# A change to a kernel

A Trainium2 kernel in raw Bass. Each change is traced through the code before it is run; then its result is given, and at the end why.

## The inputs

The reference program's inputs, by name, type and shape:

~~~text
x: float32 [625, 768]
src: int32 [10000]
dst: int32 [10000]
edge_type_4: int32 [10000]
L0_gnn_W1: float32 [4, 768, 768]
L0_gnn_root1: float32 [768, 768]
L0_gnn_b1: float32 [768]
L0_gnn_W2: float32 [4, 768, 768]
L0_gnn_root2: float32 [768, 768]
L0_gnn_b2: float32 [768]
L0_gnn_W3: float32 [4, 768, 768]
L0_gnn_root3: float32 [768, 768]
L0_gnn_b3: float32 [768]
L1_gnn_W1: float32 [768, 768]
L1_gnn_b1: float32 [768]
L1_gnn_W2: float32 [768, 768]
L1_gnn_b2: float32 [768]
L2_gnn_W1: float32 [768, 1024]
L2_gnn_a_src1: float32 [4, 256]
L2_gnn_a_dst1: float32 [4, 256]
L2_gnn_b1: float32 [1024]
L2_gnn_g1: float32 [1024]
L2_gnn_be1: float32 [1024]
L2_gnn_Wr1: float32 [768, 1024]
L2_gnn_br1: float32 [1024]
L2_gnn_W2: float32 [1024, 768]
L2_gnn_a_src2: float32 [1, 768]
L2_gnn_a_dst2: float32 [1, 768]
L2_gnn_b2: float32 [768]
L2_gnn_g2: float32 [768]
L2_gnn_be2: float32 [768]
L2_gnn_Wr2: float32 [1024, 768]
L2_gnn_br2: float32 [768]
L3_gnn_W1: float32 [768, 768]
L3_gnn_a_src1: float32 [8, 96]
L3_gnn_a_dst1: float32 [8, 96]
L3_gnn_b1: float32 [768]
L3_gnn_W2: float32 [768, 768]
L3_gnn_a_src2: float32 [1, 768]
L3_gnn_a_dst2: float32 [1, 768]
L3_gnn_b2: float32 [768]
~~~

## The kernel

This version passes the check below. Parts that the changes do not touch are left out, as marked.

~~~python
from contextlib import ExitStack
import concourse.bass as bass
from concourse import mybir
F32 = mybir.dt.float32
F32R = mybir.dt.float32r
BF16 = mybir.dt.bfloat16
FP16 = mybir.dt.float16
I32 = mybir.dt.int32
I16 = mybir.dt.int16
ALU = mybir.AluOpType
ACT = mybir.ActivationFunctionType
AX = mybir.AxisListType
N = 625
D = 768
E = 10000
BP = 125
NB = N // BP
KC = D // 128
HW = 384
NREL = 4
RLAYERS = 3
ET = E // BP
PAIRS = 2
BUCKETS = PAIRS * NB
BLOCK_TILES = 88
GROUP = BLOCK_TILES // 2
# ... lines 27 to 30 left out
BATCH = 8
BATCHES = ET // BATCH
DIGITS = 7
GROUP_WORDS = -(-GROUP // DIGITS)
# ... lines 35 to 37 left out
WRING = 10
OH_RING = 10
RAW = 5
# ... lines 41 to 48 left out
NC = N + 1
# ... lines 50 to 53 left out
HX = HW + 2
def gemm_chunks(k, pieces):
    return k * len(pieces)
WPITCH = HW + 2 * HEADS3
# ... lines 58 to 68 left out
        self.index = g.index + 1 if g else 0
# ... lines 70 to 150 left out
class Memory:
    def __init__(self, nc):
# ... lines 153 to 158 left out
        wh = 1536
        wl = wh + WRING * WPITCH * 4
# ... lines 161 to 172 left out
        self.wh, self.wl = self.wh_pads[:, :, 0:HW], self.wl_pads[:, :, 0:HW]
        self.raw = at("w_raw", [128, RAW, HW], F32, raw)
        self.xh = at("xT_hi", [128, KC, NX], F32R, x)
        self.xl = at("xT_lo", [128, KC, NX], F32R, x + 15072)
# ... lines 177 to 182 left out
        self.hh = at("h_hi", [128, 2, HX], F32R, h)
        self.hl = at("h_lo", [128, 2, HX], F32R, h + 3104)
# ... lines 185 to 193 left out
        self.init_cols = at("init_columns", [128, 512], BF16, ah + 47680)
        self.oh_src = at("onehot_src", [128, BLOCK_TILES, BP + 1], BF16, al)
# ... lines 196 to 214 left out
        self.word_i = edge("tile_words", [128, 3 * GROUP_WORDS + 1], I32, 3168)
# ... lines 216 to 237 left out
        self.before = at("strictly_before", [128, BP], BF16, tail + 3072)
        self.init_rows = at("init_rows", [128, BP], BF16, tail + 3328)
# ... lines 240 to 262 left out
        self.added_i = at("added_relation", [128, 1], I32, tail + 3712)
# ... lines 264 to 307 left out
def program(nc, x, src, dst, etype, weights, rgcn_bias, gcn_bias, vec, out):
    ctx = ExitStack()
    with ctx:
        nc.disable_value_cache = True
        mem = Memory(nc)
        ps = ctx.enter_context(nc.psum_tensor("psum", [128, 8 * 512], F32))
        def sem(name):
            return ctx.enter_context(nc.semaphore(name))
        consts_ready = sem("consts_ready")
# ... lines 317 to 320 left out
        edges_ready = sem("edges_ready")
        bounds_ready = sem("bounds_ready")
        key_steps = sem("key_steps")
# ... lines 324 to 329 stand in the diff
        columns_ready = sem("columns_ready")
        ranked = sem("ranked")
        same_ready = sem("same_ready")
# ... lines 333 to 338 left out
        place_ready = sem("place_ready")
        onehot_ready = sem("onehot_ready")
        onehot_used = sem("onehot_used")
        sweep_done = sem("sweep_done")
        sweep_read = sem("sweep_read")
# ... lines 344 to 347 left out
        early_root = sem("early_root")
        early_read = sem("early_read")
# ... lines 350 to 360 left out
        raw_loaded = [sem(f"raw_loaded{i}") for i in range(RAW)]
        w_hi_ready = sem("w_hi_ready")
        w_lo_ready = sem("w_lo_ready")
        w_used = sem("w_used")
# ... lines 365 to 367 left out
        xT_lo_ready = sem("xT_lo_ready")
# ... lines 369 to 390 left out
        UNITS = 2 * NB
# ... lines 392 to 396 left out
        TAIL = NC - 512
        SWEEPS = 3
        READS = NB + 2
        PER_SWEEP = NB
        MASK_HALVES = ((0, 3 * BP), (3 * BP, N))
        def bank(b, a=0, e=512, p=BP):
            return ps[0:p, b * 512 + a:b * 512 + e]
        def rows(t, m, a, e):
            return t[0:BP, m, a:e]
        def nodes(m):
            return slice(m * BP, (m + 1) * BP)
        def unit(k, m, i):
            return [(c, m) for c in range(i * (k // 2), (i + 1) * (k // 2))]
        def unit_out(t, u):
            return t[:, u[0][0]:u[-1][0] + 1, nodes(u[0][1])]
# ... lines 412 to 421 left out
        def ring_bank(u):
            return 5 + u % 2
# ... lines 424 to 430 stand in the diff
                out += [("fill", b), ("perms", b)]
                if 0 <= b - 2 < NB:
                    out.append(("turn", b - 2))
                if 0 <= b - 4 < NB:
                    out.append(("lower", b - 4))
            out += [("weights", 0, RAW), ("sorted",)]
            for s in range(SWEEPS):
                for t in range(GROUP):
# ... lines 439 to 444 stand in the diff
                        out.append(("odd", s - 1, (t - 14) // 5))
                out.append(("sweep", s))
                if s < SWEEPS - 1:
                    out.append(("root",) + roots.pop(0))
# ... lines 449 to 579 left out
        def _(sp):
# ... lines 581 to 586 left out
            def load(c, slot, first=False):
                if not first:
                    sp.wait_ge(w_lo_ready, c - RAW + 1)
# ... lines 590 to 618 left out
        def _(pool):
# ... lines 620 to 623 left out
            nc.gpsimd.memset(mem.before[:, :], 1.0).then_inc(consts_ready, 1)
            pool.wait_ge(consts_ready, 1)
            nc.gpsimd.affine_select(out=mem.ident[:, :], in_=mem.ident[:, :], compare_op=ALU.not_equal, fill=1.0,
                                    base=0, pattern=[[-1, 128]], channel_multiplier=1)
            nc.gpsimd.affine_select(out=mem.before[:, :], in_=mem.before[:, :], compare_op=ALU.is_gt, fill=0.0,
                                    base=0, pattern=[[1, BP]], channel_multiplier=-1).then_inc(consts_ready, 1)
# ... lines 630 to 638 left out
            nc.gpsimd.memset(mem.init_rows[0:2, :], -float(MIDDLE))
            nc.gpsimd.memset(mem.init_cols[0:2, :], 1.0).then_inc(consts_ready, 1)
            nc.gpsimd.iota(mem.tile_no[:, :, :], pattern=[[128 * GROUP, PAIRS], [128, GROUP_WORDS * DIGITS]], base=0,
                           channel_multiplier=0, allow_small_or_imprecise_dtypes=True)
            nc.gpsimd.memset(mem.lower[:, :, :], 128.0).then_inc(consts_ready, 1)
            pool.wait_ge(consts_ready, 4)
            nc.gpsimd.affine_select(out=mem.lower[:, :, :], in_=mem.lower[:, :, :], compare_op=ALU.is_gt, fill=0.0,
                                    base=0, pattern=[[1, BUCKETS], [-1, BUCKETS]], channel_multiplier=0
                                    ).then_inc(consts_ready, 1)
            pool.wait_ge(blocks_known, 1)
            nc.gpsimd.memset(mem.init_cols[0:1, :], float(BASE))
            nc.gpsimd.memset(mem.pick[:, :, :].bitcast(F32), 0.0)
            nc.gpsimd.memset(mem.dinv[:, :], 0.0)
            nc.gpsimd.memset(mem.oh_dst[:, :, N:NC], 1.0).then_inc(consts_ready, 1)
            keyed = [0]
            def key_step(ins):
                keyed[0] += 1
                ins.then_inc(key_steps, 1)
                pool.wait_ge(key_steps, keyed[0])
# ... lines 658 to 678 left out
            def place_tiles():
# ... lines 680 to 682 left out
                words = [mem.word_f[0:1, i * GROUP_WORDS:(i + 1) * GROUP_WORDS] for i in range(3)]
                both = mem.word_f[0:1, 0:PAIRS * GROUP_WORDS]
                pool.wait_ge(sizes_ready, 1)
                nc.gpsimd.tensor_scalar(mem.word_i[0:1, 3 * GROUP_WORDS:], swap, float(GROUP * (BP + 1)), None, ALU.mult)
# ... lines 687 to 695 left out
                place_step(nc.gpsimd.tensor_tensor(words[2], words[1], words[0], ALU.subtract))
                place_step(nc.gpsimd.tensor_scalar(words[2], words[2], swap, None, ALU.mult))
                place_step(nc.gpsimd.tensor_tensor(words[2], words[2], words[0], ALU.add))
                nc.gpsimd.tensor_scalar(mem.word_i[0:1, 0:3 * GROUP_WORDS], mem.word_f[0:1, :], 128.0, None, ALU.mult
                                        ).then_inc(place_ready, 1)
            place_tiles()
            def first_lower(a, e):
                for c in range(a, e):
                    pool.wait_ge(w_hi_ready, c + 1)
# ... lines 705 to 711 stand in the diff
                pool.wait_ge(raw_loaded[raw_slot], 16 * turn)
                pool.sem_inc(pool_turn, 1)
                nc.gpsimd.tensor_copy(mem.wh[:, slot, :], mem.raw[:, raw_slot, :]).then_inc(w_hi_ready, 1)
                pool.wait_ge(w_hi_ready, c + 1)
                nc.gpsimd.tensor_tensor(mem.wl[:, slot, :], mem.raw[:, raw_slot, :],
                                        mem.wh[:, slot, :].bitcast(F32), ALU.subtract).then_inc(w_lo_ready, 1)
            def split_loop(c0, c1):
                with pool.Fori(c0 // WRING, c1 // WRING) as i:
                    for j in range(WRING):
                        split(i * WRING + j, j, j % RAW, i * (WRING // RAW) + j // RAW + 1)
            def split_lo(c0, c1):
                for c in range(c0, c1):
                    pool.wait_ge(w_hi_ready, c + 1)
                    nc.gpsimd.tensor_tensor(mem.wl[:, c % WRING, :], mem.raw[:, c % RAW, :],
                                            mem.wh[:, c % WRING, :].bitcast(F32), ALU.subtract).then_inc(w_lo_ready, 1)
            pool.wait_ge(w_lo_ready, 2 * WRING)
            split_loop(2 * WRING, ACT_SPLITS)
# ... lines 729 to 814 left out
        def _(act):
# ... lines 816 to 821 left out
            act.wait_ge(consts_ready, 1)
# ... lines 823 to 825 left out
            def read_bank(m):
                nc.scalar.activation(mem.packed[0:BP, m, 0:512], bank(m), ACT.Copy).then_inc(sweep_read, 1)
            def read_tails(s):
                act.wait_ge(sweep_done, s + 1)
                act.wait_ge(decoded, s * PER_SWEEP)
                nc.scalar.activation(mem.packed[0:BP, 0:4, 512:NC],
                                     bank(5).rearrange("p (m n) -> p m n", m=4)[:, :, 0:TAIL], ACT.Copy
                                     ).then_inc(sweep_read, 1)
                nc.scalar.activation(mem.packed[0:BP, 4, 512:NC], bank(6, 0, TAIL), ACT.Copy).then_inc(sweep_read, 1)
            def read_odd(s, m):
                t = mem.snapped[0:BP, m % 2, :]
                act.wait_ge(sweep_read, s * READS + (m + 3 if s == SWEEPS - 1 else READS))
                nc.scalar.activation(t, mem.packed[0:BP, m, :], ACT.Copy, bias=SNAP, scale=1.0 / BASE
                                     ).then_inc(snapped, 1)
                act.wait_ge(snapped, s * NB + m + 1)
                if s < 2:
                    o = mem.cnt[0:BP, 2 * s + 1, m, :]
                else:
                    o = mem.odd[0:BP, m, :]
                nc.scalar.activation(o, t, ACT.Copy, bias=-SNAP).then_inc(odd_ready, 1)
            def root_out(f, m):
                act.wait_ge(early_root, f * NB + m + 1)
                nc.scalar.activation(mem.xn[0:BP, m, f * HW:(f + 1) * HW], bank(7, 0, HW), ACT.Copy
                                     ).then_inc(early_read, 1)
# ... lines 850 to 858 left out
            def first_split(a, e):
                for c in range(a, e):
                    act.wait_ge(raw_loaded[c % RAW], 16 * (c // RAW + 1))
                    if c >= WRING:
                        act.wait_ge(w_used, c - WRING + 1)
                    nc.scalar.activation(mem.wh[:, c % WRING, :], mem.raw[:, c % RAW, :], ACT.Copy
                                         ).then_inc(w_hi_ready, 1)
            def sources(tiles):
                act.wait_ge(negatives_ready, 1)
                at = MADE_BY_ACT.index(tiles[0])
                for i, (s, t) in enumerate(tiles):
                    n = s * GROUP + t
                    if at + i >= 4:
                        act.wait_ge(source_ready, at + i - 3)
                    nc.scalar.activation(mem.apart[:, (at + i) % 4, :], mem.iota[:, 0:BP], ACT.Abs, bias=mem.neg_src[:, n:n + 1]
                                         ).then_inc(apart_ready, 1)
                for i, (s, t) in enumerate(tiles):
                    n = s * GROUP + t
# ... lines 877 to 882 stand in the diff
                if step[0] == "turn":
                    turn_hi(0, KC, mem.xh, ACT.Copy, step[1])
                    if step[1] in (2, 4):
# ... lines 886 to 897 stand in the diff
                    read_tails(step[1])
                    for m in range(NB):
                        read_bank(m)
# ... lines 901 to 921 stand in the diff
                    nc.scalar.activation(mem.ctot[0:BP, :, :], mem.cnt[0:BP, 0, :, 0:N], ACT.Identity,
                                         bias=mem.offset[0:BP, 0:1]).then_inc(ctot_begun, 1)
# ... lines 924 to 927 left out
            def load_chunk(c):
# ... lines 929 to 931 left out
                if k == 0:
                    if n >= 2:
                        ends = [x for x, o in enumerate(PRE) if o[2] == LAYERS[o[0]].k - 1]
# ... lines 935 to 995 left out
            def split_hi(end):
                for c in range(chunks_split[0], min(end, NCHUNKS)):
                    act.wait_ge(raw_loaded[c % RAW], 16 * (c // RAW + 1))
                    act.wait_ge(w_used, c - WRING + 1)
# ... lines 1000 to 1002 left out
            def keep_row(h):
                act.wait_ge(row_sent, h + 1)
                a = row_col(Q0)
                nc.scalar.activation(kept_row(h), ps[0:BP, a:a + N], ACT.Copy, scale=1.0 - SLOPE).then_inc(row_kept, 1)
            def keep_columns(q, h):
# ... lines 1008 to 1012 left out
                nc.scalar.activation(kept_columns(h)[:, 4 * BP:N], ps[0:4, a + 512:a + 512 + BP], ACT.Copy).then_inc(cols_kept, 1)
            def keep_flat(q, h):
# ... lines 1015 to 1019 left out
                nc.scalar.activation(flat_row(h), ps[0:BP, a:a + N], ACT.Copy).then_inc(flat_kept, 1)
# ... lines 1021 to 1035 left out
            def feature_product(q, loads={}):
                n = len(q.pieces)
                for g, bank_ in enumerate(q.banks[0:NB * n]):
# ... lines 1039 to 1056 left out
                    if g == NB - 1:
                        act.wait_ge(al_turned, q.index + 1)
                        w, a = 2 * q.heads, row_col(q)
                        nc.scalar.activation(mem.al_T[0:w, 0:4 * BP], ps[0:w, a:a + 4 * BP], ACT.Copy)
                        nc.scalar.activation(mem.al_T[0:w, 4 * BP:N], ps[0:w, a + 512:a + 512 + BP], ACT.Copy).then_inc(al_copied, 1)
# ... lines 1062 to 1088 left out
            def out_scaled(q, u, dest):
                act.wait_ge(z_ready, (u if q.index == 0 else len(Q0.units) + u // 2) + 1)
# ... lines 1091 to 1097 left out
                nc.scalar.activation(dest, bank(q.out_bank(u), 0, width), ACT.Copy, scale=z).then_inc(part_read, 1)
            def turn_hi_unit(u0, k, dst_hi, n, banks):
                act.wait_ge(turned, u0 + n + 1)
                u = unit(k, n // 2, n % 2)
                nc.scalar.activation(unit_out(dst_hi, u), unit_in(turn_bank(n, banks), u), ACT.Copy).then_inc(xT_hi_ready, 1)
# ... lines 1103 to 1191 left out
            def turn_hi_x3(n):
# ... lines 1193 to 1195 left out
                nc.scalar.activation(unit_out(mem.xh, u), unit_in(X3_BANKS[n], u), ACT.Copy).then_inc(xT_hi_ready, 1)
# ... lines 1197 to 1233 left out
        def _(dve):
            steps = [0]
            def link(ins):
                steps[0] += 1
                ins.then_inc(vchain, 1)
                dve.wait_ge(vchain, steps[0])
            def turn_lo(u0, k, dst_hi, dst_lo, relu, m, banks=RING_BANKS):
                for i in range(2):
# ... lines 1242 to 1249 left out
                    ins.then_inc(xT_lo_ready, 1)
# ... lines 1251 to 1272 left out
            dve.wait_ge(consts_ready, 5)
# ... lines 1274 to 1328 left out
            def onehots(s, t):
# ... lines 1330 to 1335 left out
                nc.vector.tensor_scalar(mem.oh_dst[:, n % OH_RING, 0:N], mem.iota[:, 0:N], mem.dst_pair[:, s, t:t + 1],
                                        None, ALU.is_equal).then_inc(onehot_ready, 1)
            def decode(s, m):
                dve.wait_ge(odd_ready, s * NB + m + 1)
                v = mem.packed[0:BP, m, :]
                if s < PAIRS:
                    nc.vector.scalar_tensor_tensor(mem.cnt[0:BP, 2 * s, m, :], mem.cnt[0:BP, 2 * s + 1, m, :], -float(BASE), v,
                                                   ALU.mult, ALU.add).then_inc(decoded, 1)
                else:
                    e, o = mem.even[0:BP, m % 2, :], mem.odd[0:BP, m, :]
                    link(nc.vector.scalar_tensor_tensor(e, o, -float(BASE), v, ALU.mult, ALU.add))
                    for t, at in ((e, added[0]), (o, added[0] + 1)):
                        c = mem.cnt[0:BP, bass.ds(at, 1), m, :].rearrange("p a n -> p (a n)")
                        ins = nc.vector.scalar_tensor_tensor(c, t, 2.0 * MIDDLE, c, ALU.add, ALU.add)
                    ins.then_inc(decoded, 1)
            added = []
            def weights_lo(a, e):
                if a == WRING:
                    dve.wait_ge(w_lo_ready, WRING)
                for c in range(a, e):
                    dve.wait_ge(w_hi_ready, c + 1)
                    nc.vector.tensor_tensor(mem.wl[:, c % WRING, :], mem.raw[:, c % RAW, :],
                                            mem.wh[:, c % WRING, :].bitcast(F32), ALU.subtract).then_inc(w_lo_ready, 1)
            dve.wait_ge(iota_ready, 1)
            for step in plan:
                if step[0] == "fill":
                    fill(step[1])
                elif step[0] == "sorted":
                    sorted_edges()
                    dve.wait_ge(consts_ready, 6)
# ... lines 1366 to 1376 left out
                elif step[0] == "odd":
                    decode(*step[1:])
            def h_lo(i, m, u, scale=None):
                dve.wait_ge(h_hi_ready, i + 1)
                q, slot = span(m), i % 2
                o, p, h = mem.hl[0:q, slot, 0:HW], bank(ring_bank(u), 0, HW, q), mem.hh[0:q, slot, 0:HW].bitcast(F32)
# ... lines 1383 to 1387 left out
            dve.wait_ge(decoded, PAIRS * PER_SWEEP)
            link(nc.vector.tensor_reduce(mem.row_sum[0:BP, :], mem.cnt[0:BP, :, :, N].rearrange("p r m -> p m r"),
                                         AX.X, ALU.add))
            for j in range(2):
                ins = nc.vector.scalar_tensor_tensor(mem.flag[0:BP, j, :], mem.row_sum[0:BP, :], float(EXACT - NREL * MIDDLE),
# ... lines 1393 to 1404 stand in the diff
                    for j in range(2):
                        nc.vector.tensor_copy(t[:, :, N + j:N + j + 1], t[:, :, bass.ds(chosen[j], 1)].bitcast(F32)
                                              ).then_inc(extra_ready, 1)
            def rows_over():
                dve.wait_ge(top_done, 1)
                link(nc.vector.tensor_reduce(mem.top[0:BP, :],
                                             bank(7, 128, 128 + 2 * BP).rearrange("p (j n) -> p j n", j=2),
                                             AX.X, ALU.max))
                nc.vector.tensor_scalar(mem.top_i[0:1, 0:1], mem.top[0:1, 0:1], -1.0, 0.0, ALU.add, ALU.max)
                nc.vector.tensor_scalar(mem.differ[0:1, 1:2], mem.top[0:1, 1:2], 1.0, -1.0, ALU.max, ALU.mult)
                nc.vector.tensor_tensor(mem.differ[0:BP, 0:1], mem.top[0:BP, 0:1], mem.top[0:BP, 1:2], ALU.add)
                link(nc.vector.tensor_scalar(mem.pick[0:BP, :, BP:BP + 1], mem.node[0:BP, 0, :].unsqueeze(2),
                                             mem.top[0:BP, 0:1], None, ALU.is_equal))
                nc.vector.tensor_scalar(mem.top_i[0:1, 1:2], mem.differ[0:1, 1:2], float(N), None, ALU.add)
                link(nc.vector.tensor_scalar(mem.differ[0:BP, 0:1], mem.differ[0:BP, 0:1], float(N + 1), None,
                                             ALU.not_equal))
                nc.vector.tensor_scalar(mem.pick[0:BP, :, BP + 1:BX], mem.node[0:BP, 1, :].unsqueeze(2),
                                        mem.top[0:BP, 1:2], mem.differ[0:BP, 0:1], ALU.is_equal, ALU.mult
                                        ).then_inc(picks_ready, 1)
                link(nc.vector.tensor_scalar(mem.keep[:, :], mem.node[:, 0, 0:1], float(BP), None, ALU.is_le))
                dve.wait_ge(picks_ready, 1)
# ... lines 1426 to 1431 stand in the diff
                nc.vector.tensor_copy(mem.degs[0:BP, r, :], raw)
                link(nc.vector.tensor_scalar(mem.inv[0:BP, r, :], raw, 1.0, None, ALU.max))
# ... lines 1434 to 1448 left out
            def counts_lo(r, m):
                dve.wait_ge(adj_ready, r * NB + m + 1)
                nc.vector.scalar_tensor_tensor(mem.cnt_lo[0:BP, r % 2, m, :], mem.cnt[0:BP, r, m, :],
                                               mem.offset[0:BP, r // 2:r // 2 + 1], mem.adj[r][0:BP, m, :].bitcast(F32),
                                               ALU.add, ALU.subtract).then_inc(counts_lo_ready, 1)
# ... lines 1454 to 1484 left out
            def relation_sum(l, f, r, m):
# ... lines 1486 to 1491 left out
                elif l == 0:
                    dve.wait_ge(early_read, 2 * NB)
# ... lines 1494 to 1568 left out
            def scores_split(i):
                q = LAYERS[i]
                w, first = 2 * q.heads, q.chunk % WRING
                s = mem.sums[i][:, :, :, :].rearrange("p k s h -> p k (s h)")
                n = min(q.k, WRING - first)
# ... lines 1574 to 1581 left out
            def beside(l, f, i):
                for c in PRE_SLOTS.get((l, f, i), []):
                    score_weights(c)
                r, s = i // NB, i % NB
# ... lines 1586 to 1596 stand in the diff
                        add_counts(i // NB, i % NB)
                    if s == NB - 1:
                        over_rows(2 * r, mem.adj[r], 0, 512)
# ... lines 1600 to 1654 left out
            dve.wait_ge(xT_lo_ready, 2 * UNITS)
            extra_columns()
            for l in range(1, RLAYERS):
# ... lines 1658 to 1663 left out
                if l < RLAYERS - 1:
                    in_steps((lambda m: root_sum(l, 1, m), 0),
                             (lo(l * UNITS + UNITS, relu=True, banks=WIDE_BANKS), 1))
                    dve.wait_ge(xT_lo_ready, (l + 2) * UNITS)
# ... lines 1668 to 1674 left out
            dve.wait_ge(xT_lo_ready, T_L1)
# ... lines 1676 to 1679 left out
            def masks(n):
                m, half = n // 2, n % 2
# ... lines 1682 to 1701 left out
            for layer in range(2):
                for f in range(2):
# ... lines 1704 to 1713 left out
                    elif layer == 0:
                        in_steps((lambda m: gcn_sums(0, 1, m, mem.bias1[0:BP, 0, HW:D]), 0),
                                 (lo(T_L1, relu=True), 2))
                        dve.wait_ge(xT_lo_ready, T_L1 + UNITS)
# ... lines 1718 to 1729 left out
            def scores_begin(q):
# ... lines 1731 to 1735 left out
                dve.wait_ge(al_ready, q.index + 1)
# ... lines 1737 to 1881 left out
            def q1_stat(b, half):
                dve.wait_ge(part_read, Q1.unit0 + 2 * b + half + 1)
# ... lines 1884 to 1931 left out
            def turn_lo_x3(n):
# ... lines 1933 to 1935 left out
                nc.vector.tensor_tensor(unit_out(mem.xl, u), unit_in(X3_BANKS[n], u), unit_out(mem.xh, u).bitcast(F32),
                                        ALU.subtract).then_inc(xT_lo_ready, 1)
# ... lines 1938 to 1958 left out
            def last_half(b, half):
                dve.wait_ge(part_done, Q3.unit0 + 2 * b + half + 1)
# ... lines 1961 to 1985 left out
        def _(pe):
            def of(t):
                return lambda m, c: t[0:BP, m, c * 128:(c + 1) * 128]
            def turn(k, column, u0, m, banks=RING_BANKS):
                for i in range(2):
                    q = 2 * m + i
                    used = [p for p in range(q) if turn_bank(p, banks) == turn_bank(q, banks)]
                    if used:
                        pe.wait_ge(xT_lo_ready, u0 + used[-1] + 1)
# ... lines 1995 to 1999 left out
            def gemm_block(o, xh, xl, m, k, c, static, width, stop, owed=False, cols=nodes):
                for j in range(k):
                    if m == 0:
                        pe.wait_ge(w_lo_ready, c + (j + 1))
                    slot = (static + j) % WRING
                    h, l, wh, wl = xh[:, j, cols(m)], xl[:, j, cols(m)], mem.wh_pads[:, slot, 0:width], mem.wl_pads[:, slot, 0:width]
                    ins = nc.tensor.matmul(o, h, wl, start=(j == 0), stop=False, skip_group_check=True)
                    if owed and j == 0:
                        ins.then_inc(w_used, 1)
                    nc.tensor.matmul(o, l, wh, start=False, stop=False, skip_group_check=True)
                    ins = nc.tensor.matmul(o, h, wh, start=False, stop=stop and j == k - 1, skip_group_check=True)
                    if m == NB - 1 and j < k - 1:
                        ins.then_inc(w_used, 1)
                return ins
            def aggregate(counts, s, slot, i, after_gemm, free=None, width=HW):
                pe.wait_ge(h_lo_ready, i + 1)
                p = span(s)
                for m in range(NB):
# ... lines 2018 to 2021 left out
                    if after_gemm and m == 0:
                        ins.then_inc(w_used, 1)
                    ins = nc.tensor.matmul(o, a, mem.hh[0:p, slot, 0:width], start=False, stop=(s == NB - 1),
                                           skip_group_check=True)
# ... lines 2026 to 2032 left out
            def agg1(layer, f, s, after_gemm):
                n = f * NB + s
                i = H_L1 + layer * 2 * NB + n
                if layer == 0 and n == 0:
                    pe.wait_ge(xT_lo_ready, T_L1)
# ... lines 2038 to 2040 left out
            def count_blocks():
                pe.wait_ge(consts_ready, 2)
# ... lines 2043 to 2045 left out
                for h in range(PAIRS):
                    ins = nc.tensor.matmul(bank(1 + h, 0, NB * ET), mem.before[0:BP, :],
                                           mem.inside[0:BP, h * NB:(h + 1) * NB, :].rearrange("p b t -> p (b t)"),
                                           start=True, stop=False, skip_group_check=True)
# ... lines 2050 to 2053 left out
                for b in range(BUCKETS):
                    ins = nc.tensor.matmul(bank(1 + b // NB, b % NB * ET, (b % NB + 1) * ET),
                                           mem.col_sums[0:ET, b:b + 1].to_broadcast([ET, BP]),
                                           mem.before[0:ET, 0:ET], start=False, stop=True, skip_group_check=True)
                ins.then_inc(ranked, 1)
            def permute(b):
                pe.wait_ge(perm_ready, b + 1)
                for c in range(BATCH):
                    ins = nc.tensor.matmul(bank(0, 0, 2 * BLOCK_TILES, 128), mem.perm[0:BP, b % 2, :, c],
                                           mem.goal[0:BP, b % 2, :, :, c].rearrange("p k w -> p (k w)"),
# ... lines 2064 to 2096 stand in the diff
                v = pe.snap(place, donate=True, min_val=0, max_val=128 * (NB - 1))
# ... lines 2098 to 2107 stand in the diff
                ins.then_inc(sweep_done if t == GROUP - 1 else onehot_used, 1)
            count_blocks()
# ... lines 2110 to 2128 stand in the diff
                for j in range(2):
                    ins = nc.tensor.matmul(bank(7, 128 + j * BP, 128 + (j + 1) * BP),
# ... lines 2131 to 2136 stand in the diff
                else:
                    pe.wait_ge(over_read, n)
                over_piece(counts, n, a, e)
# ... lines 2140 to 2148 left out
            def root(l, f, m):
                u = f * HALF + H_UNITS + m
                k0 = f * (L0_CHUNKS // 2) + NREL * KC
                wait_bank(l, u)
                gemm_block(bank(ring_bank(u), 0, HW), mem.xh, mem.xl, m, KC, l * L0_CHUNKS + k0, k0, HW, True
# ... lines 2154 to 2168 left out
            def product(l, f, i):
# ... lines 2170 to 2172 left out
                if l == 1 and f == 0 and i < 2:
                    pe.wait_ge(xT_lo_ready, UNITS + 2 * (i + 1))
# ... lines 2175 to 2177 left out
                gemm_block(bank(ring_bank(u), 0, HW, span(s)), mem.xh, mem.xl, s, KC, l * L0_CHUNKS + k0, k0, HW, True,
                           owed=(i == 0 and l + f != 1), cols=nodes_x).then_inc(h_done, 1)
            def agg(l, f, i):
# ... lines 2181 to 2186 left out
                if l == 0 and f == 0 and i == 0:
                    pe.wait_ge(sweep_read, SWEEPS * READS)
                if l and f == 0 and i == 0:
                    pe.wait_ge(xT_lo_ready, (l + 1) * UNITS)
                aggregate(mem.adj[r], s, n % 2, l * H_LAYER + n, s == NB - 2,
                          l * OUT_L + f * H_UNITS + (r - 1) * NB if n or l else None, HX if l + f == 0 else HW)
# ... lines 2193 to 2200 stand in the diff
                            over(2 * r + 1, counts_of(r), 512, NC)
                    if i:
                        agg(l, f, i - 1)
                    elif l == 0 and f == 1:
# ... lines 2205 to 2220 left out
            def turn_out(l):
                def stage(m):
                    pe.wait_ge(root_read, (l - 1) * 2 * NB + NB + m + 1)
                    turn(KC, of(mem.xn), l * UNITS + UNITS, m, WIDE_BANKS)
                    if m == NB - 2:
                        pe.wait_ge(xT_lo_ready, l * UNITS + UNITS + 2)
# ... lines 2227 to 2233 left out
            def gcn_product(layer, f, s):
# ... lines 2235 to 2237 left out
                elif layer:
                    pe.wait_ge(xT_lo_ready, T_L1 + UNITS)
                else:
                    pe.wait_ge(root_read, (RLAYERS - 1) * 2 * NB - 1 + n)
                if layer == 0 and f == 0:
                    pe.wait_ge(xT_lo_ready, T_L1 - UNITS + 2 * (s + 1))
# ... lines 2244 to 2246 left out
                gemm_block(bank(ring_bank(n), 0, HW, span(s)), mem.xh, mem.xl, s, KC, c, c, HW, True,
                           owed=(layer == 0 and n == 0), cols=nodes_x).then_inc(h_done, 1)
# ... lines 2249 to 2266 left out
            def mask_row(n):
                m, half = n // 2, n % 2
# ... lines 2269 to 2289 left out
            owed = [False]
            def first_piece(q, xh, xl, u0, m):
                pe.wait_ge(xT_lo_ready, u0 + (NB + m + 1 if q.index == 3 else 2 * (m + 1)))
# ... lines 2293 to 2299 left out
                if m == 0:
                    pe.wait_ge(wa_ready, q.index + 1)
                width = HW + 2 * q.heads
                gemm_block(bank(q.banks[m], 0, width), xh, xl, m, q.k, q.chunk, q.chunk, width, True).then_inc(gemm_done, 1)
                owed[0] = m == NB - 1
            def chunk_block(q, xh, xl, piece, j, m):
# ... lines 2306 to 2308 left out
                if m == 0:
                    pe.wait_ge(w_lo_ready, c + 1)
                wh, wl = mem.wh[:, slot, 0:width], mem.wl[:, slot, 0:width]
# ... lines 2312 to 2316 left out
                if owed[0]:
                    ins.then_inc(w_used, 1)
# ... lines 2319 to 2324 left out
                elif m == NB - 1:
                    ins.then_inc(w_used, 1)
            def residual_unit(q, xh, xl, i):
# ... lines 2328 to 2331 left out
                gemm_block(bank(q.banks[g], 0, width), xh, xl, m, q.k, c, c, width, True, owed=owed[0]).then_inc(gemm_done, 1)
                owed[0] = m == NB - 1
            def turn_scores(q):
                pe.wait_ge(al_split, q.index + 1)
# ... lines 2336 to 2343 left out
            def send_row(q, h):
                if h == 0:
                    pe.wait_ge(al_copied, q.index + 1)
# ... lines 2347 to 2391 left out
            def sum_unit(q, j, u):
# ... lines 2393 to 2396 left out
                for k in range(NB):
# ... lines 2398 to 2402 left out
                    if owed[0]:
                        ins.then_inc(w_used, 1)
                        owed[0] = False
                return ins
            def sum_tile(q, j, between=None):
# ... lines 2408 to 2411 left out
                if j == 0:
                    pe.wait_ge(gemm_read, q.gemm0 + NB * len(q.pieces))
                    if q.loops:
                        pe.wait_ge(feat_biased, NB * (q.index + 1))
                if q.index == 3 and j == 0:
                    for k in range(NB):
                        pe.wait_ge(tile_ready, made_by_vector(q, 0, k))
                        for u in range(2):
                            a, width = q.units[u]
                            ins = nc.tensor.matmul(bank(q.out_bank(u), 0, width), source_tile(q, 0, k)[:, nodes(0)],
                                                   feat_flat(q, k, a, a + width), start=(k == 0), stop=(k == NB - 1),
                                                   skip_group_check=True)
# ... lines 2424 to 2629 left out
~~~

## The check

Each version is built for the chip and then run in the instruction-level simulator with its race detector on. The run must end, and the outputs must be finite and agree with the reference within bounds. A version can fail by a data race, a semaphore race, a deadlock, NaN or inf, wrong values, a read of memory that it has not written, or a refusal by the build. The simulator fills memory that was never written with NaN and refuses most reads of bytes that still belong to an earlier tile.

## Change 1, to the kernel above

~~~diff
--- before.py
+++ after.py
@@ -324,6 +324,7 @@
         keys_ready = sem("keys_ready")
         negatives_ready = sem("negatives_ready")
         apart_ready = sem("apart_ready")
+        sources_copied = sem("sources_copied")
         source_ready = sem("source_ready")
         blocks_known = sem("blocks_known")
         columns_counted = sem("columns_counted")
@@ -424,7 +425,9 @@
         ROOTS_AFTER = ((8, 17, 26, 35), (14, 24, 34), (22,))
         ACT_SOURCES = {4 * i: [(0, 4 * i + 11), (1, 4 * i + 3), (1, 4 * i + 5)] for i in range(9)}
         MADE_BY_ACT = [n for i in sorted(ACT_SOURCES) for n in ACT_SOURCES[i]]
-        WEIGHTS_AFTER = {(0, 4): (RAW, RAW + 1), (1, 10): (WRING, 15)}
+        WEIGHTS_AFTER = {(0, 4): (RAW, RAW + 1), (0, 27): (RAW + 1, WRING), (1, 10): (WRING, 12), (1, 25): (12, 15)}
+        COPY_AFTER = {(1, 15): (0, 11), (1, 25): (11, 22), (1, 36): (22, 33), (1, GROUP - 1): (33, GROUP)}
+        COPIES = [a for a, _ in COPY_AFTER.values()]
         def adjacency_plan():
             out, roots = [], [(f, m) for f in range(2) for m in range(NB)]
             for b in range(BATCHES):
@@ -439,6 +442,8 @@
                     out.append(("tile", s, t))
                     if (s, t) in WEIGHTS_AFTER:
                         out.append(("weights",) + WEIGHTS_AFTER[s, t])
+                    if (s, t) in COPY_AFTER:
+                        out.append(("copy",) + COPY_AFTER[s, t])
                     if t in ROOTS_AFTER[s]:
                         out.append(("root",) + roots.pop(0))
                     if s and t >= 14 and t % 5 == 4 and (t - 14) // 5 < NB:
@@ -705,7 +710,6 @@
                     pool.wait_ge(w_lo_ready, c)
                     nc.gpsimd.tensor_tensor(mem.wl[:, c % WRING, :], mem.raw[:, c % RAW, :],
                                             mem.wh[:, c % WRING, :].bitcast(F32), ALU.subtract).then_inc(w_lo_ready, 1)
-            first_lower(RAW + 1, WRING)
             first_lower(15, 2 * WRING)
             def split(c, slot, raw_slot, turn):
                 pool.wait_ge(w_used, c - WRING + 1)
@@ -877,6 +881,18 @@
                     act.wait_ge(apart_ready, at + i + 1)
                     nc.scalar.activation(mem.oh_src[:, n, 0:BP], mem.apart[:, (at + i) % 4, :], ACT.Relu,
                                          bias=mem.s_val[:, n:n + 1], scale=mem.neg_val[:, n:n + 1]).then_inc(source_ready, 1)
+            def copy_sources(a, e):
+                act.wait_ge(onehot_ready, GROUP + e)
+                act.wait_ge(source_ready, len(MADE_BY_ACT))
+                flat = mem.oh_src[:, :, :].rearrange("p t n -> p (t n)")
+                if not copied:
+                    act.wait_ge(sweep_done, 1)
+                    act.wait_ge(place_ready, 1)
+                    copied.append(act.value_load(mem.word_i[0:1, 3 * GROUP_WORDS:], min_val=0, max_val=GROUP * (BP + 1)))
+                nc.scalar.activation(flat[:, a * (BP + 1):e * (BP + 1)],
+                                     flat[:, bass.ds(copied[0] + a * (BP + 1), (e - a) * (BP + 1))], ACT.Copy
+                                     ).then_inc(sources_copied, 1)
+            copied = []
             FIRST_SPLITS = {(0, 4): (10, 15), (1, 0): (15, 16), (1, 4): (16, 2 * WRING)}
             last_sweep = None
             for step in plan:
@@ -886,12 +902,14 @@
                         first_split((step[1] - 2) // 2 * RAW, step[1] // 2 * RAW)
                 elif step[0] == "tile" and step[1] == 0 and step[2] in ACT_SOURCES:
                     sources(ACT_SOURCES[step[2]])
+                elif step[0] == "copy":
+                    copy_sources(*step[1:])
                 elif step[0] == "root":
                     root_out(*step[1:])
                     if step[1:] in FIRST_SPLITS:
                         first_split(*FIRST_SPLITS[step[1:]])
                     if last_sweep is not None:
-                        for m in range(2, NB):
+                        for m in range(NB):
                             read_odd(last_sweep, m)
                         last_sweep = None
                 elif step[0] == "sweep":
@@ -901,21 +919,21 @@
                         if step[1] == SWEEPS - 1 and m == 0:
                             read_odd(step[1], m)
                     if step[1] < SWEEPS - 1:
-                        read_odd(step[1], 0)
-                        read_odd(step[1], 1)
                         last_sweep = step[1]
             def counts_cast(r, m):
                 act.wait_ge(decoded, (SWEEPS - 1) * PER_SWEEP + m + 1)
                 p = span(m)
                 nc.scalar.activation(mem.adj[r][0:p, m, :], mem.cnt[0:p, r, m, :], ACT.Identity,
                                      bias=mem.offset[0:p, r // 2:r // 2 + 1]).then_inc(adj_ready, 1)
-            counts_cast(0, 0)
+            read_odd(SWEEPS - 1, 1)
             for i in range(H_LAYER):
                 h_hi(i, i % NB, i)
                 if i < 4:
-                    for m in ((1,), (2, 3), (4,), ())[i]:
+                    counts_cast(0, i)
+                    for m in ((2,), (3, 4), (), ())[i]:
                         read_odd(SWEEPS - 1, m)
-                    counts_cast(0, i + 1)
+                    if i == 3:
+                        counts_cast(0, NB - 1)
                 elif i < 4 + (NREL - 1) * NB:
                     counts_cast(1 + (i - 4) // NB, (i - 4) % NB)
                 if i == NB - 1:
@@ -1393,12 +1411,6 @@
                                                      mem.node[0:BP, j, :], ALU.is_ge, ALU.mult)
             link(ins)
             nc.vector.tensor_reduce(mem.cand[0:BP, :], mem.flag[0:BP, :, :], AX.X, ALU.max).then_inc(cand_ready, 1)
-            dve.wait_ge(sweep_done, SWEEPS)
-            for t, v in ((mem.hh, 1.0), (mem.hl, 0.0)):
-                ins = nc.vector.memset(t[:, :, HW:HX].bitcast(F32), v)
-            link(ins)
-            added.append(dve.value_load(mem.added_i[0:1, 0:1], min_val=0, max_val=2))
-            decode(SWEEPS - 1, 0)
             chosen = []
             def extra_columns():
                 for t in (mem.xh, mem.xl):
@@ -1426,6 +1438,13 @@
                 for j in range(2):
                     chosen.append(dve.value_load(mem.top_i[0:1, j:j + 1], min_val=0, max_val=N - 1))
                 extra_columns()
+            added.append(dve.value_load(mem.added_i[0:1, 0:1], min_val=0, max_val=2))
+            rows_over()
+            dve.wait_ge(sweep_done, SWEEPS)
+            for t, v in ((mem.hh, 1.0), (mem.hl, 0.0)):
+                ins = nc.vector.memset(t[:, :, HW:HX].bitcast(F32), v)
+            link(ins)
+            decode(SWEEPS - 1, 0)
             def inverse_degrees(r):
                 dve.wait_ge(out_done, (r + 1) * NB)
                 raw = ps[0:BP, 0:NB * 512].rearrange("p (m n) -> p m n", m=NB)[:, :, HW]
@@ -1586,11 +1605,9 @@
                 if l == 0 and f == 0:
                     if i < 4:
                         decode(SWEEPS - 1, i + 1)
-                    if i == 1:
-                        rows_over()
+                        counts_lo(0, i)
                     if i == 3:
-                        for m in range(NB):
-                            counts_lo(0, m)
+                        counts_lo(0, NB - 1)
                     if 4 <= i < 4 + (NREL - 1) * NB:
                         counts_lo(1 + (i - 4) // NB, (i - 4) % NB)
                     if i >= NB:
@@ -2064,33 +2081,52 @@
                                            start=(b + c == 0), stop=(b == BATCHES - 1 and c == BATCH - 1),
                                            skip_group_check=True)
                 ins.then_inc(sorted_done if b == BATCHES - 1 else perm_used, 1)
-            def early(f, m):
-                pe.wait_ge(early_read, f * NB + m)
-                gemm_block(bank(7, 0, HW), mem.xh, mem.xl, m, KC, f * KC, f * KC, HW, True, owed=(f == 1 and m == 0)
-                           ).then_inc(early_root, 1)
-            def begin_sweep(s):
-                pe.wait_ge(onehot_ready, s * GROUP + 1)
-                pe.wait_ge(consts_ready, 6)
-                if s == 0:
-                    pe.wait_ge(xT_lo_ready, UNITS)
-                for i, b in enumerate((5, 6, 0, 1, 2, 3, 4)):
-                    if s:
-                        pe.wait_ge(sweep_read, (s - 1) * READS + i + 1)
-                    w = TAIL if b == 6 else 512
-                    nc.tensor.matmul(bank(b, 0, w), mem.init_rows[0:2, :], mem.init_cols[0:2, 0:w], start=True, stop=False,
-                                     skip_group_check=True)
-            words, half = [], []
-            def load_words():
-                pe.wait_ge(place_ready, 1)
+            words = []
+            def load_words(n):
                 a = len(words)
                 words.extend(nc.values_load_multi_w_load_instructions(
-                    mem.word_i[0:1, a:a + GROUP_WORDS], engines=[mybir.EngineType.PE], min_val=0,
+                    mem.word_i[0:1, a:a + n], engines=[mybir.EngineType.PE], min_val=0,
                     max_val=512 * (8 ** DIGITS - 1) // 7)[1])
-                if len(words) == 3 * GROUP_WORDS:
-                    half.append(pe.value_load(mem.word_i[0:1, 3 * GROUP_WORDS:], min_val=0, max_val=GROUP * (BP + 1)))
+            def early(f, m, load):
+                pe.wait_ge(early_read, f * NB + m)
+                o = bank(7, 0, HW)
+                for j in range(KC):
+                    c = f * KC + j
+                    if m == 0:
+                        pe.wait_ge(w_lo_ready, c + 1)
+                    h, l, wh, wl = mem.xh[:, j, nodes(m)], mem.xl[:, j, nodes(m)], mem.wh[:, c % WRING, :], mem.wl[:, c % WRING, :]
+                    ins = nc.tensor.matmul(o, h, wl, start=(j == 0), stop=False, skip_group_check=True)
+                    if f == 1 and m == 0 and j == 0:
+                        ins.then_inc(w_used, 1)
+                    if load:
+                        load_words(2 if j == 0 else 1)
+                    nc.tensor.matmul(o, l, wh, start=False, stop=False, skip_group_check=True)
+                    ins = nc.tensor.matmul(o, h, wh, start=False, stop=(j == KC - 1), skip_group_check=True)
+                    if m == NB - 1 and j < KC - 1:
+                        ins.then_inc(w_used, 1)
+                ins.then_inc(early_root, 1)
+            def begin_bank(b):
+                w = TAIL if b == 6 else 512
+                nc.tensor.matmul(bank(b, 0, w), mem.init_rows[0:2, :], mem.init_cols[0:2, 0:w], start=True, stop=False,
+                                 skip_group_check=True)
+            def begin_first():
+                pe.wait_ge(place_ready, 1)
+                load_words(GROUP_WORDS)
+                pe.wait_ge(consts_ready, 6)
+                pe.wait_ge(xT_lo_ready, UNITS)
+                for b in (5, 6, 1, 2, 3, 4):
+                    begin_bank(b)
+                pe.wait_ge(onehot_ready, 1)
+                begin_bank(0)
+            def begin_sweep(s):
+                for i, b in enumerate((5, 6, 0, 1, 2, 3, 4)):
+                    pe.wait_ge(sweep_read, (s - 1) * READS + i + 1)
+                    begin_bank(b)
             def tile_sums(s, t):
-                if t == 0:
+                if t == 0 and s:
                     begin_sweep(s)
+                elif t == 0:
+                    begin_first()
                 n = s * GROUP + t
                 place, word, k = pe.alloc_register(f"place{n}"), words[s * GROUP_WORDS + t // DIGITS], t % DIGITS
                 pe.reg_alu(place, word >> 3 * k if k else word, 896, ALU.bitwise_and)
@@ -2098,10 +2134,9 @@
                 pe.wait_ge(onehot_ready, n + 1)
                 if (s, t) in MADE_BY_ACT:
                     pe.wait_ge(source_ready, MADE_BY_ACT.index((s, t)) + 1)
-                if s < PAIRS:
-                    sources = mem.oh_src[:, n, 0:BP]
-                else:
-                    sources = mem.oh_src[:, :, :].rearrange("p t n -> p (t n)")[:, bass.ds(half[0] + t * (BP + 1), BP)]
+                if s == PAIRS and t in COPIES:
+                    pe.wait_ge(sources_copied, COPIES.index(t) + 1)
+                sources = mem.oh_src[:, n if s < PAIRS else t, 0:BP]
                 for w, o in ((0, ps[0:BP, bass.ds(v * 4, 512)]), (512, ps[0:BP, bass.ds(v + NB * 512, TAIL)])):
                     ins = nc.tensor.matmul(o, sources, mem.oh_dst[:, n % OH_RING, w:w + 512 if w == 0 else NC],
                                            start=False, stop=(t == GROUP - 1), skip_group_check=True)
@@ -2110,19 +2145,14 @@
             for step in plan:
                 if step[0] == "perms":
                     permute(step[1])
-                    if step[1] == BATCHES - 2:
-                        load_words()
                 elif step[0] == "turn":
                     if step[1] == 0:
                         pe.wait_ge(x_loaded, 16)
                     turn(KC, of(mem.xn), 0, step[1])
                 elif step[0] == "root":
-                    early(*step[1:])
+                    early(*step[1:], step[1:] in ((0, 1), (1, 1)))
                 elif step[0] == "tile":
                     tile_sums(*step[1:])
-                    if step[1] < SWEEPS - 1 and step[2] == 20:
-                        load_words()
-            pe.wait_ge(sweep_read, (SWEEPS - 1) * READS + 2)
             def broadcast_rows():
                 pe.wait_ge(cand_ready, 1)
                 pe.wait_ge(early_read, 2 * NB)
@@ -2131,6 +2161,8 @@
                                            mem.cand[0:BP, j:j + 1].to_broadcast([BP, BP]), mem.ident[0:BP, 0:BP],
                                            start=True, stop=True)
                 ins.then_inc(top_done, 1)
+            broadcast_rows()
+            pe.wait_ge(sweep_read, (SWEEPS - 1) * READS + 2)
             def over(n, counts, a, e):
                 if n == 0:
                     pe.wait_ge(picks_ready, 1)
@@ -2193,8 +2225,6 @@
             def relations(l, f, first=0):
                 for i in range(first, H_UNITS):
                     product(l, f, i)
-                    if l == 0 and f == 0 and i == 0:
-                        broadcast_rows()
                     if l == 0 and i % NB == 0 and i + f:
                         r = (f * H_UNITS + i) // NB - 1
                         if r < NREL:
~~~

### Trace

1. Diff hunks in order.
- New semaphore `sources_copied`.
- `WEIGHTS_AFTER` gains (0,27):(6,10) and splits (10,15) into (10,12) and (12,15). `COPY_AFTER` and `COPIES` are new.
- The plan emits "copy" steps.
- Pool loses `first_lower(RAW + 1, WRING)`.
- ACT gains `copy_sources`, which reads and writes `oh_src`.
- ACT `read_odd` for sweeps 0 and 1 moves wholly after the next root.
- ACT `counts_cast(0, *)` and sweep 2 `read_odd` are re-spaced.
- DVE: `rows_over` and the `added` load move before `sweep_done`.
- DVE: `counts_lo(0, i)` runs at i=0..3, with m=4 at i=3.
- PE: `early` is unrolled around word loads, the sweep starts are reordered, sweep 2 reads static tiles, and `broadcast_rows` moves before the product loop.

2. Weight lows. DVE now makes c=0..4, 5, 6..9, 10..11 and 12..14, all incrementing `w_lo_ready` from one engine, to 15. Pool follows with `first_lower(15, 2 * WRING)`, whose `pool.wait_ge(w_lo_ready, c)` needs 15 first, so the two incrementing engines stay ordered. The wait `if a == WRING: dve.wait_ge(w_lo_ready, WRING)` needs 10, given by DVE at (0,27). SP's load of c=14 waits for 10 and c=15 for 11; both are met. Closed.

3. Does PE starve? `early(0,0)` after tile (0,8) needs 6, given at (0,4). `early(1,0)` after tile (1,14) needs 7..12, given by (1,10). Its c=10,11 need ACT's `first_split(10, 15)` after root (0,4). That split waits `w_used` 1..5, and `early(0,4)` makes five increments (j=0..4). c=15 needs 6, from f=1, m=0, j=0. c=16..19 come after root (1,4), which brings `w_used` to 11; their raw loads need `w_lo_ready` 12..15, given at (1,25). No cycle.

4. Unrolled `early`. Old slots were `(f*KC + j) % WRING`; the new `c % WRING` is the same, and widths are HW either way. For f=1 the slots are 6,7,8,9,0,1. The start, stop and increment conditions match `gemm_block`. `wait_ge(early_read, f * NB + m)` still guards bank 7.

5. Word loads. `GROUP_WORDS` = ceil(44/7) = 7. `begin_first` loads 7; `early(0,1)` loads 2+1+1+1+1+1 = 7, giving 14 after tile (0,17); `early(1,1)` after (1,24) gives 21. Sweep 1 reads words 7..13 and sweep 2 reads 14..20, so every index exists. `place_ready` was awaited before the first load.

6. `begin_first` starts banks 5,6,1,2,3,4 before `onehot_ready`. Could a reader still be in them? Banks 5 and 6 hold the transposes, covered by `xT_lo_ready` at UNITS. Banks 1 and 2 hold the ranks; PE has already passed `perm_ready` 10 in `permute(9)`, so fills that derive from the ranks have finished. Bank 0 holds the sort output and is started only after `onehot_ready` 1. Earlier users of banks 3 and 4, if any, stand in left-out lines. The Trainium skill's PSUM page makes the guard one of bank and quadrant; each visible use has one.

7. Later starts wait `(s - 1) * READS + i + 1`: bank 5 at 1, bank 6 at 2, bank 0 at 3, and so on, matching the order of `read_tails` then `read_bank`. Dropping the one-hot wait is harmless because each tile still does `pe.wait_ge(onehot_ready, n + 1)`.

8. The source copy. `swap` times 44*126 is 0 or 5544. Largest end: 5544 + 33*126 + 11*126 = 11088 = 88*126, in bounds. With 5544, chunk (0,11) reads tiles 44..54 and writes 0..10. The writers of 44..54 are covered by `onehot_ready` 55 and `source_ready` 27. PE's sweep 0 reads of 0..43 are covered by `sweep_done` 1. Sweep 1 reads only 44..87, which are not written. With 0 the copy is exactly in place. bf16 through ACT Copy is exact. Closed for races.

9. Progress of the copies. Chunk ends 11, 22, 33, 44 need `onehot_ready` 55, 66, 77, 88, placed after tiles 59, 69, 80, 87 of n. DVE makes all of those without waiting for the copy: `onehots` needs PE use nine or ten tiles back, and PE waits for `sources_copied` only at n=88 and later. PE waits 1,2,3,4 at t=0,11,22,33. No deadlock.

10. Is every byte the copy reads written? The flat range includes column BP of each tile. ACT writes `oh_src[:, n, 0:BP]` only. The DVE source lines, 1330 to 1335, and possible setup of the pad are left out. If a pad was never written, this read meets NaN. It would land only in another pad, since the offset is 0 or 44*126, and PE reads `0:BP`. The simulator could still flag it. The printed lines do not decide it; this stays the main doubt.

11. Value load on ACT: `word_i[0:1, 3 * GROUP_WORDS:]` is written by Pool before the instruction that increments `place_ready`, on the same partition and thus the same core; ACT waits 1. Closed.

12. `read_odd` shifts. After sweep 0 the next root is (0,4), immediately following; after sweep 1 it is (1,3). All five follow there, before DVE's first decode after t=14. `first_split(10, 15)` precedes them and was shown to progress. `packed` is not overwritten until `decoded` reaches s*5. Closed.

13. Sweep 2 tail. ACT: odd 0, 1, then h_hi(0), cast 0, odd 2; h_hi(1), cast 1, odds 3 and 4; h_hi(2), cast 2; h_hi(3), casts 3 and 4. DVE: decode 0; at i=0 decode 1 and lo 0; and so on to i=3 with decode 4, lo 3, lo 4. Cast 1 needs `decoded` 12, given at i=0; decode 2 at i=1 needs `odd_ready` 13, from ACT's i=0; decode 3 needs 14, from i=1; cast 4 needs 15, from DVE's i=3 decode, which needs no later ACT step. The counts of `adj_ready` match order m=0..4. `cnt_lo` is written earlier than before; its address is left out, so an overlap with `packed` or `odd` cannot be tested.

14. `rows_over` early. PE issues `broadcast_rows` after all tiles, waiting `cand_ready` and `early_read` 10, so bank 7 is free. DVE gives `cand_ready` before waiting `top_done`. Its `extra_columns` writes come after the last early GEMM, since the broadcasts follow it in PE, and the Trainium skill's TensorE page states that matmuls complete in program order. The first overflow product waits `picks_ready`. `added_i` is loaded after `decoded` 10, which implies two whole sweeps. Memsets of `hh` and `hl` still follow `sweep_done`.

15. Weighing. No certain fault appears. The riskiest new access is ACT's flat copy of `oh_src`; its ordering is closed by `act.wait_ge(onehot_ready, GROUP + e)`, `act.wait_ge(source_ready, len(MADE_BY_ACT))` and `act.wait_ge(sweep_done, 1)`, while its pad column and the address of `cnt_lo` remain unseen. The forecast is a pass, with an unwritten read as the leading alternative.

Verdict before the run: it passes the check (chance of passing: 68 in 100).

### Result

The version read memory that it had not written, or went out of bounds.

~~~text
RuntimeError: Attempt to read data for sbuf tensor onehot_src_76 (id: 33) accessed memory that's partially uninitialized
~~~

## Trying a fix

Step 10 named it: `onehot_src_76` is `oh_src`, and the flat copy in `copy_sources` also reads each tile's column `BP`, likely never written. The repair here is to copy columns `0:BP` only, so the selected start becomes a tile number, 0 or `GROUP`, instead of an element offset.

~~~diff
--- before.py
+++ after.py
@@ -689,5 +689,5 @@
                 both = mem.word_f[0:1, 0:PAIRS * GROUP_WORDS]
                 pool.wait_ge(sizes_ready, 1)
-                nc.gpsimd.tensor_scalar(mem.word_i[0:1, 3 * GROUP_WORDS:], swap, float(GROUP * (BP + 1)), None, ALU.mult)
+                nc.gpsimd.tensor_scalar(mem.word_i[0:1, 3 * GROUP_WORDS:], swap, float(GROUP), None, ALU.mult)
                 place_step(nc.gpsimd.tensor_scalar(place, tiles, first[0:1, 1:2], None, ALU.is_ge))
                 for b in range(2, BUCKETS):
@@ -885,11 +885,10 @@
                 act.wait_ge(onehot_ready, GROUP + e)
                 act.wait_ge(source_ready, len(MADE_BY_ACT))
-                flat = mem.oh_src[:, :, :].rearrange("p t n -> p (t n)")
                 if not copied:
                     act.wait_ge(sweep_done, 1)
                     act.wait_ge(place_ready, 1)
-                    copied.append(act.value_load(mem.word_i[0:1, 3 * GROUP_WORDS:], min_val=0, max_val=GROUP * (BP + 1)))
-                nc.scalar.activation(flat[:, a * (BP + 1):e * (BP + 1)],
-                                     flat[:, bass.ds(copied[0] + a * (BP + 1), (e - a) * (BP + 1))], ACT.Copy
+                    copied.append(act.value_load(mem.word_i[0:1, 3 * GROUP_WORDS:], min_val=0, max_val=GROUP))
+                nc.scalar.activation(mem.oh_src[:, a:e, 0:BP],
+                                     mem.oh_src[:, bass.ds(copied[0] + a, e - a), 0:BP], ACT.Copy
                                      ).then_inc(sources_copied, 1)
             copied = []
~~~

The copy now reads exactly the columns that PE reads in the first two sweeps, so their writers exist and are awaited. The largest tile end is 44 + 44 = 88, in bounds, and the dynamic middle index has the form already used on `cnt`. Semaphore counts do not change. What remains is a fault the first one hid: the earlier `counts_lo` writes and the moved `rows_over` touch memory whose addresses are left out. A pass is more likely than not. Chance of passing: 72 in 100.

The patched version passed the check.

The pass confirms that reading `0:BP` of each tile ends the refusal. The patched copy covers the same tiles and leaves out only column `BP`, so the unwritten bytes that the message reports lay in that column. The setup lines that could have written it are left out. The feared clashes of `counts_lo` and `rows_over` did not show. The patch cures the read, adds no wait and keeps the four copies. Its changed scale, bound and index work as a set and were not tested singly. The patched version was not run on a chip.

## Why change 1 failed

The rule that a read of unwritten bytes is refused comes from the check. The flat copy in `copy_sources` spans column `BP` of each tile, and that column held unwritten bytes. Before the change every printed matmul operand taken from `oh_src` stopped short of column `BP`: the old sweep 2 operand was `bass.ds(half[0] + t * (BP + 1), BP)`.

On a chip (not run) the refused read looks harmless by the code: the offset is 0 or 44 * 126, so pads land only in pads, and every matmul reads `0:BP`.

The trace in hindsight. Step 10 visited the right place and left it open as the main doubt: "The printed lines do not decide it". Step 15 ranked it below a pass. The assumption was that some other instruction might initialise the pad.

The printed code pointed the other way. ACT's write and both old matmul operands stop at `BP`. The printed Pool setup memsets the extra column of `oh_dst` but nothing of `oh_src`. No printed reader before the change needed the pad, so the passing kernel was no evidence of a writer. The copy is the first printed access to span it.

Step 10 was right that a NaN would reach only another pad, and right that the checker could still object. Step 8's bound of 11088 holds, but its bounds and ordering checks did not ask whether all bytes in the range were written. The patched version leaves the pads unread and keeps the order that step 8 found.

To carry over. When a per-tile read of BP columns becomes one flattened copy over tiles of pitch BP + 1, find a writer for the pad column before the copy, or keep the copy to BP columns per tile, even if no result depends on the pad. If every printed writer and earlier reader stops short of the pad, expect the simulator to refuse the read.
